# A change to a kernel

A Trainium2 kernel in raw Bass. Each change is traced through the code before it is run; then its result is given, and at the end why.

## The inputs

From the reference program:

~~~python
kernel_name = 'mk_flamingo_gated_d2_seqx_r4_414dc5'
~~~

The reference program's inputs, by name, type and shape:

~~~text
x: float32 [8, 112, 256]
ctx_768: float32 [8, 375, 192]
g_xattn: float32 [2]
g_ffn: float32 [2]
L0_xattn_Wq: float32 [256, 256]
L0_xattn_bq: float32 [256]
L0_xattn_Wk: float32 [192, 256]
L0_xattn_bk: float32 [256]
L0_xattn_Wv: float32 [192, 256]
L0_xattn_bv: float32 [256]
L0_xattn_Wo: float32 [256, 256]
L0_xattn_bo: float32 [256]
L0_ffn_ln_gamma: float32 [256]
L0_ffn_ln_beta: float32 [256]
L0_ffn_abel_w: float32 [256, 256]
L0_ffn_abel_b: float32 [256]
L0_ffn_moe_gate_w: float32 [256, 8]
L0_ffn_moe_gate_b: float32 [8]
L0_ffn_ew1: float32 [8, 256, 512]
L0_ffn_eb1: float32 [8, 512]
L0_ffn_ew2: float32 [8, 512, 256]
L0_ffn_eb2: float32 [8, 256]
L0_ffn_gens: float32 [3, 256, 256]
L0_ffn_gc_w: float32 [512, 1]
L0_ffn_gc_b: float32 [1]
L1_xattn_Wq: float32 [256, 1024]
L1_xattn_Wk: float32 [192, 1024]
L1_xattn_Wv: float32 [192, 1024]
L1_xattn_Wo: float32 [1024, 256]
L1_xattn_bo: float32 [256]
L1_xattn_q_down: float32 [256, 32]
L1_xattn_q_up: float32 [32, 1024]
L1_xattn_q_alpha: float32 [1]
L1_xattn_k_down: float32 [192, 32]
L1_xattn_k_up: float32 [32, 1024]
L1_xattn_k_alpha: float32 [1]
L1_xattn_v_down: float32 [192, 32]
L1_xattn_v_up: float32 [32, 1024]
L1_xattn_v_alpha: float32 [1]
L1_xattn_o_down: float32 [1024, 32]
L1_xattn_o_up: float32 [32, 256]
L1_xattn_o_alpha: float32 [1]
L1_xattn_Wk_ipa: float32 [192, 1024]
L1_xattn_Wv_ipa: float32 [192, 1024]
L1_ffn_Wg_s: float32 [512, 256]
L1_ffn_Wu_s: float32 [512, 256]
L1_ffn_Wd_s: float32 [256, 512]
L1_ffn_Wg: float32 [8, 512, 256]
L1_ffn_Wu: float32 [8, 512, 256]
L1_ffn_Wd: float32 [8, 256, 512]
L1_ffn_Wr: float32 [8, 256]
L1_ffn_rb: float32 [8]
~~~

## The kernel

This version passes the check below. Parts that the changes do not touch are left out, as marked.

~~~python
from contextlib import ExitStack
import concourse.bass as bass
from concourse import mybir
F32 = mybir.dt.float32
F16 = mybir.dt.float16
U32 = mybir.dt.uint32
ALU = mybir.AluOpType
ACT = mybir.ActivationFunctionType
AX = mybir.AxisListType
B, S, C = 8, 112, 256
KV, CKV = 375, 192
H = 16
K2 = CKV - 128
CHUNK = 125
NCH = KV // CHUNK
T = B * S
HT = T // 2
E = 8
FF = 512
NM = FF // 128
WS = 64.0
CLAMP = 10000.0
EPS = 1e-5
IPA = 4
ORG = KV - IPA
RANK = 32
HS = 16.0
OS = 16.0
SQ, DEG = 2, 8
# ... lines 30 to 32 left out
for _n, _l in (("bq", C), ("bo0", C), ("abel_b", C), ("gate_b", E), ("bo1", C), ("rb", E)):
    ROW[_n] = (_at, _l)
    _at += _l
ROWS = _at
PA0 = {"Wq": (0, C), "Wo": (2 * C, C), "abel": (4 * C, C), "gate": (6 * C, E), "router1": (6 * C + 2 * E, E)}
# ... lines 38 to 43 stand in the diff
LN_SMALL = 7
class Layer:
    def __init__(self, index, dim):
        self.index, self.dim = index, dim
        self.width = H * dim
# ... lines 49 to 62 left out
        if index == 0:
            at = {0: 0, 1: 3, 2: 5, 3: 7, 4: 9, 5: 11}
            out_at = {0: 5, 1: 8}
        else:
            at = {n: min(15, n) for n in range(len(self.front))}
            out_at = {0: 4, 1: 5, 2: 11}
        self.steps = [[] for _ in range(H)]
        for n, u in enumerate(self.front):
            self.steps[at[n]].append(("front", u))
        for n, u in enumerate(self.out):
            self.steps[out_at[n]].append(("out", u))
    def units(self, kinds):
        n, found = 0, []
        for h in range(H):
            for kind, u in self.steps[h]:
                if kind in kinds:
                    found.append((h, kind, u, n))
# ... lines 80 to 83 left out
def build(nc, a, out):
    ctx = ExitStack()
    with ctx:
# ... lines 87 to 92 left out
        ZA = sb("Z", [128, B, C])
        Z = ZA[0:S]
# ... lines 95 to 100 left out
        W1 = sb("W1", [128, 2, 8 * 1024], F16)
# ... lines 102 to 107 left out
        SC = flat[0:S, 768:768 + 2 * KV].rearrange("p (a n) -> p a n", a=2)
        OB = flat[0:S, 1536:1536 + 1024]
        PT = flat[0:CHUNK, 2560:2560 + 2 * NCH * S].bitcast(F16)\
# ... lines 111 to 127 left out
        lora_s = sb("lora_s", [128, 4])
# ... lines 129 to 141 left out
        gam = sb("gam", [S, 4, C])
        b1 = sb("b1", [128, E, NM])
        bcur = sb("bcur", [128, 2, NM])
        KI = sb("KI", [128, 2, 8, B * IPA], F16)
# ... lines 146 to 150 left out
        pb = [ctx.enter_context(nc.psum_tensor(f"pb{i}", [128, 512], F32)) for i in range(8)]
        SB_, TB_, OBK, GB = pb[0:2], pb[2:4], pb[4:6], pb[6:8]
        wdB = ZA[:, :, :].rearrange("p b c -> p (b c)")[:, 0:2 * T].rearrange("p (a n) -> p a n", a=2)
        wd_dram = [nc.dram_tensor(f"wd_scratch{l}", [E, 2, HT], F32).ap() for l in range(2)]
        vi_dram = nc.dram_tensor("vi_scratch", [B * IPA, 2, 1024], F16).ap()
        kT = [[KT[:, (2 * p + q) * 3000:(2 * p + q + 1) * 3000].rearrange("p (t k) -> p t k", t=8)
               for q in range(2)] for p in range(2)]
        MW = KT[:, :].rearrange("p (u q n) -> p u q n", u=2, q=2)
# ... lines 159 to 165 stand in the diff
        RT = KF[:, 2, :].rearrange("p (q g k n) -> p q g k n", q=2, g=3, k=2)
        RF = KF[:, 3, :].bitcast(F32).rearrange("p (g k n) -> p g k n", g=3, k=2)
        eyes = qflat[:, 0:(DEG - 1) * 128].rearrange("p (t n) -> p t n", n=128)
        eye = sg[:, :, :].rearrange("p a b -> p (a b)")[:, 0:512]
        def w0(name, q, k):
# ... lines 171 to 177 left out
        names = """x_in small_in ident_set const_set ones_set below_set
            tanh_done lora_scale
            chunk_lora_mm chunk_added chunk_hi chunk_lo
            ln_stats ln_aggr ln_small ln_sqrt ln_norm ln_tmm ln_thi ln_tlo
            ipa_mm ipa_hi ipa_lo ipa_stored ipa_ctx ffn mix halves0 halves1""".split()
        s = {n: sem(n) for n in names}
        s["chunk_in"] = [sem(f"chunk_in{i}") for i in range(STAGES)]
        for L in range(2):
# ... lines 186 to 188 left out
            for n in """m_in0 m_in1 m_hi m_lo u_mm u_act u_wt u_hf u_hi u_lo d_mm wd_mm wd_act wd_lo wd_out
                    w_in0 w_in1 moved rt_mm rt_lg rt_m8 rt_i8 rt_sm rt_wd rt_act f_mm f_act f_dve""".split():
                s[f"{n}_{L}"] = sem(f"{n}_{L}")
# ... lines 192 to 194 left out
        LD = VF[0:3 * RANK, 0:DOWN_N + UP_N]
        LO, at = {}, 0
        for factor, length in (("qd", C), ("kd", 256), ("vd", 256), ("od", 1024),
                               ("qu", 1024), ("ku", 1024), ("vu", 1024), ("ou", C)):
            LO[factor] = at
            at += length
        def lo_(name, c0, n):
            return LD[:, LO[name] + c0:LO[name] + c0 + n]
        chunks0 = [
            (128, PA0_N, a["pa0"], W0[:, 0, :], W0[:, 1, :], []),
            (128, 6 * C, a["kv0"], WKV0[:, 0:3, :].rearrange("p a n -> p (a n)"),
             [(slice(0, 128), 0, 2 * C, WKV0[:, 3, :]),
              (slice(K2, 128), 2 * C, 2 * C, WKV0[K2:128, 1, :]),
              (slice(K2 + 32, K2 + 33), 4 * C, 2 * C, WKV0[K2 + 32:K2 + 33, 2, :])], []),
            (1, ROWS, a["rows"], RW[:, 0, :], RW[:, 1, :], []),
            (E, C, a["eb2"], eb2[:, 0, :], eb2[:, 1, :], []),
        ]
        for k in range(2):
            for g in range(2):
                c0, c1 = g * 4 * KV, (g + 1) * 4 * KV
                low = slice(0, K2 if k else 128)
                chunks0.append((128, 4 * KV, a["ctxT"][k, :, c0:c1], cT[:, 0, k, c0:c1],
                                [(low, 0, 4 * KV, cT[low, 1, k, c0:c1])], []))
        half = UP_N // 2
        lora_cols = [(0, DOWN_N), (DOWN_N, half), (DOWN_N + half, half)]
        LORA_CHUNKS = len(lora_cols)
        chunks1 = []
        for j, (c0, w) in enumerate(lora_cols):
            rows = slice(2 * RANK, 3 * RANK) if j == 0 else slice(RANK, 2 * RANK)
            chunks1.append((3 * RANK, w, a["lora"][:, c0:c0 + w], LD[:, c0:c0 + w],
                            [(rows, 0, w, LD[rows, c0:c0 + w])], []))
        def context_cut(dst, j):
            hi = dst[:, 0, j * 2048:(j + 1) * 2048]
            return hi, [(slice(0, 128), 0, 1024, dst[:, 1, j * 2048:j * 2048 + 1024]),
                        (slice(K2, 128), 1024, 1024, hi[K2:128, 1024:2048])]
        for name, j, kk, cols, dn, up in [("q", 0, 256, 1024, "qd", "qu"), ("k", 1, 256, 1024, "kd", "ku"),
                                          ("v", 2, 256, 1024, "vd", "vu"), ("o", 3, 1024, C, "od", "ou")]:
            lora = []
            for kt in range(kk // 128):
                for c0 in range(0, cols, 512):
                    w = min(512, cols)
# ... lines 236 to 242 stand in the diff
        chunks = chunks0 + chunks1
        lora_before = [sum(len(c[5]) for c in chunks[:n]) for n in range(len(chunks) + 1)]
        def staged(n, c0, w):
            o = (n % STAGES) * CHUNK_N + c0
            return flat[0:chunks[n][0], o:o + w]
        def chunks_sync(sp, first, last):
            for n in range(first, last):
                if n >= STAGES:
                    sp.wait_ge(s["chunk_lo"], n - STAGES + 1)
# ... lines 252 to 300 stand in the diff
            st_, ag_, sm_, nn_ = s["ln_stats"], s["ln_aggr"], s["ln_small"], s["ln_norm"]
            if r:
                dve.wait_ge(nn_, B * r)
            for b in range(B):
                dve.bn_stats(stats[:, b, :], src[:, b, :]).then_inc(st_, 1)
# ... lines 306 to 310 left out
            dve.tensor_scalar(lnc[:, 0, :], mv[:, :, 1], EPS, None, ALU.add).then_inc(sm_, 1)
# ... lines 312 to 318 left out
            dve.tensor_scalar(lnc[:, 5, :], lnc[:, 4, :], -0.5, 1.5, ALU.mult, ALU.add).then_inc(sm_, 1)
# ... lines 320 to 322 left out
            for b in range(B):
                dve.tensor_scalar(dst[:, b, :], src[:, b, :], mv[:, b, 0:1], lnc[:, 6, b:b + 1],
                                  ALU.subtract, ALU.mult).then_inc(nn_, 1)
# ... lines 326 to 329 left out
        def turn_tensor(pe, r, src):
            for n, (k, g) in enumerate(GROUPS):
# ... lines 332 to 334 left out
                for j in range(4):
                    mm = pe.transpose(GB[i % 2][:, j * S:(j + 1) * S], src[:, 4 * g + j, k * 128:(k + 1) * 128],
                                      identf[0:S, 0:S])
                mm.then_inc(s["ln_tmm"], 1)
# ... lines 339 to 354 left out
        def counts(L):
            F, U = len(L.front), len(L.front) + len(L.out)
# ... lines 357 to 359 left out
        def unit_numbers(L, where, bv, bs):
# ... lines 361 to 369 left out
            found, done = [], 0
# ... lines 371 to 374 left out
        def prologue_units(L):
            found, done = [], 0
# ... lines 377 to 380 left out
        def tail_units(L):
            F, U, hiF, hiU = counts(L)
            n0, h0 = 2 * F + (B - 2) * U + len(L.out), 2 * hiF + (B - 2) * hiU + (hiU - hiF)
            found, done = [], 0
# ... lines 385 to 388 left out
        def front_done(L, bv, bs, which):
            F, U, _, _ = counts(L)
            last = {"q": len(L.q_units), "k": len(L.q_units) + len(L.k_units),
# ... lines 392 to 401 left out
        def context_products(w, j, cols, tokens):
            if w is WKV0:
                at = [w[:, n, j * C:(j + 1) * C][:, cols] for n in range(4)]
            else:
                first, second = (w[:, q, j * 2048:(j + 1) * 2048] for q in range(2))
                at = [first[:, 0:1024][:, cols], first[:, 1024:2048][:, cols], first[:, 1024:2048][:, cols],
# ... lines 408 to 410 left out
        def attention_tensor(pe, L):
# ... lines 412 to 419 left out
            def unit(kind, u, n, ns, bv, bs, behind=1):
# ... lines 421 to 423 left out
                if u[0] == "q":
                    for t in range(L.qt):
                        i = 0
                        for k in range(2):
                            for qa, qb in PARTS:
                                mm = pe.matmul(bank[:, t * S:(t + 1) * S], wq(qa, k, u[1] * 4 + t),
# ... lines 430 to 432 left out
                        if l == 0:
                            for q in range(2):
                                mm = pe.matmul(bank[:, t * S:(t + 1) * S], row("bq", q)[:, t * 128:(t + 1) * 128],
                                               ones16[:, 0:S], start=False, stop=(q == 1))
                elif u[0] == "k":
                    pairs = context_products(kv, kj, slice(u[1] * 128, (u[1] + 1) * 128),
                                             lambda q, k: cT[:, q, k, bass.ds(bv * KV, L.keys)])
                    for i, (w, c) in enumerate(pairs):
                        mm = pe.matmul(bank[:, 0:L.keys], w, c, start=(i == 0), stop=(i == 4))
                elif u[0] == "v":
# ... lines 443 to 445 left out
                    for i, (w, c) in enumerate(pairs):
                        mm = pe.matmul(bank[0:m, 0:L.vw], c, w, start=(i == 0), stop=(i == 4))
                elif u[0] == "i":
                    pe.wait_ge(g_free, front_done(L, bv, bs, "q"))
                    for h in range(H):
                        dst = bank[0:S, h * 2 * IPA:(h + 1) * 2 * IPA].rearrange("p (q j) -> p q j", q=2)
                        for qa in range(2):
                            mm = pe.matmul(dst, qz[:, bs % 2, qa, h, :], KI[:, :, h // 2, bass.ds(bv * IPA, IPA)],
                                           start=(qa == 0), stop=(qa == 1))
                elif u[0] == "t":
                    if u[1] == 0:
                        pe.wait_ge(s[f"o_rd{l}"], (bv + 1) * L.groups)
                    for j in range(L.qt):
                        c0 = (u[1] * 4 + j) * 128
                        mm = pe.transpose(bank[:, j * S:(j + 1) * S], OB[:, c0:c0 + 128], identf[0:S, 0:S])
                else:
                    pe.wait_ge(g_free, n - behind + 1)
                    i, last = 0, 3 * L.tiles - 1
# ... lines 464 to 467 left out
                    for q in range(2):
                        mm = pe.matmul(bank[0:S, 0:C], (os16 if l else ones16)[:, 0:S], row(f"bo{l}", q), start=False, stop=(q == 1))
                mm.then_inc(g_mm, 1)
            def scores(bv, bs, h):
# ... lines 472 to 478 left out
                for n, (qa, qb) in enumerate(PARTS):
                    mm = pe.matmul(SB_[st % 2][0:S, 0:L.keys], qz[:, bs % 2, qa, h, :],
                                   kT[bs % 2][qb][:, h // L.per_tile, 0:L.keys], start=(n == 0), stop=(n == 2))
                mm.then_inc(s[f"s_mm{l}"], 1)
            def turn(i, st):
# ... lines 484 to 486 left out
                for c in range(NCH):
                    mm = pe.transpose(TB_[st % 2][0:CHUNK, c * S:(c + 1) * S],
                                      P_[:, st % 2, c * CHUNK:(c + 1) * CHUNK], identf[0:S, 0:S])
                mm.then_inc(s[f"t_mm{l}"], 1)
            def weigh(bv, bs, h):
# ... lines 492 to 500 left out
                for c in range(NCH):
                    for qa in range(2):
                        mm = pe.matmul(psum_out(L, gs, h), PT[:, st % 2, qa, c, :],
# ... lines 504 to 506 left out
            def batch(where, bv, bs):
                todo = unit_numbers(L, where, bv, bs)
                at = {u: ns for _, kind, u, n, ns, _ in todo if kind == "out"}
# ... lines 510 to 543 left out
        def attention_scalar(act, L):
            l = L.index
            g_mm, g_hi = s[f"g_mm{l}"], s[f"g_hi{l}"]
            def unit(kind, u, n, ns, bv, bs):
# ... lines 548 to 560 left out
                elif u[0] == "k":
                    act.activation(kT[bs % 2][0][:, u[1], 0:L.keys], bank[:, 0:L.keys], ACT.Copy,
                                   scale=1.0 / WS).then_inc(g_hi, 1)
# ... lines 564 to 572 left out
            def exps(bv, bs, h):
# ... lines 574 to 579 left out
                src = SC[:, st % 2, :] if l == 0 else SB_[st % 2][0:S, 0:L.keys]
                act.activation(P_[:, st % 2, 0:L.keys], src, ACT.Exp, bias=nm[:, st % 4:st % 4 + 1],
                               scale=1.0 if l else -1.0,
# ... lines 583 to 905 left out
        SUM = [pb[4:6], pb[6:8]]
        def experts_tensor(pe, l, n, stage="rest"):
            def work(kind, ev, es, half):
                if kind == "up":
# ... lines 910 to 912 left out
                    for m in range(NM):
                        for part in range(1 + l):
# ... lines 915 to 918 left out
                            for k in range(2):
                                for qa, qb in PARTS:
                                    c = up_col(l, part, k, m)
                                    mm = pe.matmul(banks[m % len(banks)][:, 0:HT], MW[:, es % 2, qa, c:c + 128],
# ... lines 923 to 928 left out
                elif kind == "down":
                    pe.wait_ge(s[f"u_lo_{l}"], (ev * 2 + half + 1) * NM)
                    for c in range(2):
                        i, last = 0, 3 * NM - 1
                        for k in range(NM):
                            for qa, qb in PARTS:
                                c0 = up_col(l, 2, k, 0) + c * 128
                                mm = pe.matmul(SUM[half][c][:, 0:HT], MW[:, es % 2, qa, c0:c0 + 128],
# ... lines 937 to 940 left out
                    mm.then_inc(s[f"d_mm_{l}"], 1)
            experts(n, work, stage, pe)
        MN = [2048, 3072]
        def experts_scalar(act, l, n, stage):
            def work(kind, ev, es, half):
                if kind == "cut":
                    c = slice(0, 1024) if half == 0 else slice(1024, MN[l])
                    act.wait_ge(s[f"m_in{es % 2}_{l}"], (ev + 2 - es % 2) * 8)
# ... lines 949 to 952 left out
                elif kind == "up":
                    u0, us = (ev * 2 + half) * NM, (es * 2 + half) * NM
                    for m in range(NM):
                        act.wait_ge(s[f"u_mm_{l}"], u0 + m + 1)
                        if us + m >= HB:
                            act.wait_ge(s[f"u_hf_{l}"] if l else s[f"u_lo_{l}"], u0 + m - HB + 1)
# ... lines 959 to 968 left out
        def experts_vector(dve, l, n, stage):
            def work(kind, ev, es, half):
# ... lines 971 to 978 left out
                elif kind == "up":
                    u0, us = (ev * 2 + half) * NM, (es * 2 + half) * NM
                    for m in range(NM):
# ... lines 982 to 988 left out
                        if l == 1:
                            if ns >= HB:
                                dve.wait_ge(s["u_lo_1"], n_ - HB + 1)
# ... lines 992 to 997 left out
                        dve.tensor_copy(HTt[:, half, 0, m, :], hf[:, m % HB, :]).then_inc(s[f"u_hi_{l}"], 1)
                        dve.wait_ge(s[f"u_hi_{l}"], n_ + 1)
                        dve.tensor_tensor(HTt[:, half, 1, m, :], hf[:, m % HB, :], HTt[:, half, 0, m, :],
                                          ALU.subtract).then_inc(s[f"u_lo_{l}"], 1)
# ... lines 1002 to 1007 left out
        def experts_gpsimd(pool, l, n):
            def work(kind, ev, es, half):
                if kind != "up" or es < l:
                    return
                if half == 0:
                    pool.wait_ge(s[f"w_in{es % 2}_{l}"], (ev + 2 - es % 2) * 8 if l == 0 else (ev + es % 2) * 8)
# ... lines 1014 to 1020 left out
        def experts_sync(sp, l, n):
            def weights(e):
                if e >= 2:
                    sp.wait_ge(s[f"u_lo_{l}"], (e - 1) * 2 * NM)
                sp.dma_start(wdB[:, e % 2, :], wd_dram[l][e - l:e - l + 1, :, :].rearrange("a g n -> a (g n)")[0, :]
                             .partition_broadcast(128)).then_inc(s[f"w_in{e % 2}_{l}"], 16)
            for e in range(n):
# ... lines 1028 to 1035 left out
                sp.dma_start(ST[:, e % 2, 0:MN[l]], a[f"moe{l}"][e, :, :]).then_inc(s[f"m_in{e % 2}_{l}"], 16)
                if e >= 2:
                    weights(e)
        def weights_tensor(pe, l):
            pe.wait_ge(s[f"rt_wd_{l}"], 1)
            for g in range(2):
                for j in range(4):
                    mm = pe.transpose(pb[4 + g][0:E, j * S:(j + 1) * S], wd[:, 4 * g + j, :], identf[0:S, 0:S])
                mm.then_inc(s[f"wd_mm_{l}"], 1)
# ... lines 1045 to 1049 left out
        def abel_tensor(pe):
            for b in range(B):
# ... lines 1052 to 1061 left out
                for q in range(2):
                    mm = pe.matmul(GB[b % 2][0:S, 0:C], ones16[:, 0:S], row("abel_b", q), start=False, stop=(q == 1))
                mm.then_inc(s["f_mm_0"], 1)
        def abel_scalar(act):
            for b in range(B):
# ... lines 1067 to 1069 left out
                act.activation(AB[:, b, :], GB[b % 2][0:S, 0:C], ACT.Gelu, scale=1.0 / WS).then_inc(s["f_act_0"], 1)
            act.wait_ge(s["wd_act_0"], 2)
            act.activation(wdT[:, 0, :], wdf[:, :, :].rearrange("p g n -> p (g n)"), ACT.Copy).then_inc(s["wd_act_0"], 1)
# ... lines 1073 to 1091 left out
        def moved_scalar(act):
            act.wait_ge(s["d_mm_0"], 2 * E)
            for k, g in GROUPS:
                act.activation(xT[:, 0, k, g * HT:(g + 1) * HT], SUM[g][k][:, 0:HT], ACT.Copy, scale=1.0 / (WS * HS))\
                   .then_inc(s["ln_thi"], 1)
        def moved_vector(dve):
            for n, (k, g) in enumerate(GROUPS):
                dve.wait_ge(s["ln_thi"], 8 + n + 1)
                dve.scalar_tensor_tensor(xT[:, 1, k, g * HT:(g + 1) * HT], SUM[g][k][:, 0:HT], 1.0 / (WS * HS),
                                         xT[:, 0, k, g * HT:(g + 1) * HT], ALU.mult, ALU.subtract)\
                   .then_inc(s["ln_tlo"], 1)
        RES = flat[:, 0:4 * HT].rearrange("p (g k n) -> p g k n", g=2, k=2)
        def result_vector(dve, g):
            dve.wait_ge(s["d_mm_1"], 2 * E + g + 1)
            for k in range(2):
                dve.tensor_scalar(RES[:, g, k, :], SUM[g][k][:, 0:HT], 1.0 / (WS * HS), None, ALU.mult)\
                   .then_inc(s["moved_1"], 1)
        def result_tensor(pe, g):
# ... lines 1110 to 1112 left out
            for j in range(2):
                for b in range(2):
                    for k in range(2):
                        mm = pe.transpose(pb[2 * g + j][0:S, b * C + k * 128:b * C + (k + 1) * 128],
                                          RES[:, g, k, (2 * j + b) * S:(2 * j + b + 1) * S], identf[:, :])
                mm.then_inc(s["f_mm_1"], 1)
        def result_add_vector(dve, g):
            for j in range(2):
                dve.wait_ge(s["f_mm_1"], 2 * g + j + 1)
                xb = X[:, 4 * g + 2 * j:4 * g + 2 * j + 2, :].rearrange("p b c -> p (b c)")
                dve.scalar_tensor_tensor(xb, pb[2 * g + j][0:S, 0:2 * C], tg[:, 3:4], xb, ALU.mult, ALU.add)\
                   .then_inc(s["ffn"], 1)
        EU = []
        for t in range(DEG - 1, 0, -1):
            EU += [("horner", g, t) for g in range(3)]
        for _ in range(SQ):
# ... lines 1129 to 1134 stand in the diff
        def expm_tensor(pe):
            pe.wait_ge(s["e_lo"], 4)
            pe.wait_ge(s["e_f"], 6)
            for n, (kind, g, t) in enumerate(EU):
                bank = pb[n % 3]
# ... lines 1140 to 1143 left out
                if kind == "turn":
                    last = [i for i, k in enumerate(KEPT) if k < n and EU[k][1] == g][-1]
                    pe.wait_ge(s["e_f"], 6 + last + 1)
                    for c in range(2):
                        for m in range(2):
                            mm = pe.transpose(bank[:, c * 256 + m * 128:c * 256 + (m + 1) * 128],
                                              RF[:, g, m, c * 128:(c + 1) * 128], identf[:, :])
                else:
                    left = BT if kind == "horner" else RT
                    right = 2 if kind == "pair" else g
                    for m in range(2):
                        i = 0
                        for k in range(2):
                            if kind == "horner" and k == 1:
                                c0 = m * 256 + m * 128
                                pe.matmul(bank[:, c0:c0 + 128], eyes[:, 0, :], eyes[:, t - 1, :],
                                          start=False, stop=False)
                            for qa, qb in PARTS:
                                mm = pe.matmul(bank[:, m * 256:(m + 1) * 256], left[:, qa, g, k, m * 128:(m + 1) * 128],
# ... lines 1163 to 1168 stand in the diff
            act.activation(BT[:, 0, :, :, :].rearrange("p g k n -> p g (k n)"), flatg[:, 0, :, :], ACT.Copy,
                           scale=WS / 2 ** SQ).then_inc(s["e_hi"], 1)
            for g in range(3):
                act.wait_ge(s["e_f"], 2 + g + 1)
                act.activation(R16[:, 0, g, :, :], RF[:, g, :, :], ACT.Copy).then_inc(s["e_hi"], 1)
            for n, (kind, g, t) in enumerate(EU):
                act.wait_ge(s["e_mm"], n + 1)
# ... lines 1176 to 1181 stand in the diff
            for k in range(2):
                x = dve.tensor_scalar(eye[:, k * 256 + k * 128:k * 256 + (k + 1) * 128], identf[:, :], WS, None, ALU.mult)
            x.then_inc(s["e_f"], 1)
            dve.wait_ge(s["e_f"], 2)
            dve.wait_ge(s["e_in"], 32)
            for g in range(3):
                dve.scalar_tensor_tensor(RF[:, g, :, :].rearrange("p k n -> p (k n)"), flatg[:, 1, g, :],
                                         WS / 2 ** SQ / DEG, eye, ALU.mult, ALU.add).then_inc(s["e_f"], 1)
            for t in range(1, DEG):
                x = dve.tensor_scalar(eyes[:, t - 1, :], identf[:, :], WS * t, None, ALU.mult)
            x.then_inc(s["e_f"], 1)
            dve.wait_ge(s["e_hi"], 1)
            dve.scalar_tensor_tensor(BT[:, 1, :, :, :].rearrange("p g k n -> p g (k n)"), flatg[:, 0, :, :],
                                     WS / 2 ** SQ, BT[:, 0, :, :, :].rearrange("p g k n -> p g (k n)"),
                                     ALU.mult, ALU.subtract).then_inc(s["e_lo"], 1)
            for g in range(3):
                dve.wait_ge(s["e_hi"], 2 + g)
                dve.tensor_tensor(R16[:, 1, g, :, :], RF[:, g, :, :], R16[:, 0, g, :, :], ALU.subtract)\
                   .then_inc(s["e_lo"], 1)
            for n, (kind, g, t) in enumerate(EU):
                src = pb[n % 3][:, :].rearrange("p (k n) -> p k n", k=2)
                r = 2 if kind == "pair" else g
                dve.wait_ge(s["e_hi"], 4 + n + 1)
                if n in KEPT:
                    dve.wait_ge(s["e_lo"], 4 + n - 2)
                    dve.tensor_scalar(RF[:, g, :, :], src, unit_scale(n), None, ALU.mult).then_inc(s["e_f"], 1)
# ... lines 1208 to 1213 stand in the diff
            for b in range(B):
                if b >= 2:
                    pe.wait_ge(s["f_dve_0"], b - 1)
                i = 0
                for k in range(2):
                    for qa, qb in PARTS:
                        mm = pe.matmul(GB[b % 2][0:S, 0:C], xT[:, qa, k, b * S:(b + 1) * S], R16[:, qb, 2, k, :],
                                       start=(i == 0), stop=(i == 5))
                        i += 1
                mm.then_inc(s["f_mm_0"], 1)
        def gate_abel_vector(dve):
            dve.tensor_tensor(gam[:, 2, :], gam[:, 2, :], gam[:, 3, :], ALU.add).then_inc(s["mix"], 1)
            dve.wait_ge(s["mix"], 1)
            dve.wait_ge(s["f_act_0"], B)
            for b in range(B):
                if b >= HB:
                    dve.wait_ge(s["mix"], 1 + b - HB + 1)
                dve.tensor_tensor_reduce(sg[0:S, b % HB, 0:C], AB[:, b, :], gam[:, 2, :], 1.0, 0.0, ALU.mult,
                                         ALU.add, zz[:, 0, b:b + 1]).then_inc(s["mix"], 1)
        def residual_abel_vector(dve):
            dve.tensor_tensor(Y[:, :, :], Y[:, :, :], AB[:, :, :], ALU.add).then_inc(s["mix"], 1)
            dve.wait_ge(s["mix"], B + 2)
            dve.scalar_tensor_tensor(X[:, :, :].rearrange("p b c -> p (b c)"), Y[:, :, :].rearrange("p b c -> p (b c)"),
                                     tg[:, 1:2], X[:, :, :].rearrange("p b c -> p (b c)"), ALU.mult, ALU.add)\
               .then_inc(s["mix"], 1)
            dve.wait_ge(s["mix"], B + 3)
        def mix_scalar(act):
            act.wait_ge(s["mix"], 2 * B + 4)
            act.activation(zz[:, 1, :], zz[:, 0, :], ACT.Sigmoid, bias=gc_b[:, 0:1], scale=1.0)\
               .then_inc(s["f_act_0"], 1)
        def mix_vector(dve):
# ... lines 1245 to 1251 stand in the diff
                dve.scalar_tensor_tensor(Z[:, b, :], GB[b % 2][0:S, 0:C], 1.0 / WS, AB[:, b, :], ALU.mult,
                                         ALU.subtract).then_inc(s["f_dve_0"], 1)
                if b >= 1:
                    gate(b - 1)
            gate(B - 1)
            dve.wait_ge(s["mix"], done + B)
            dve.tensor_tensor(zz[:, 0, :], zz[:, 0, :], zz[:, 2, :], ALU.add).then_inc(s["mix"], 1)
            dve.wait_ge(s["f_act_0"], B + 1)
            dve.tensor_scalar(zz[:, 2, :], zz[:, 1, :], tg[:, 1:2], None, ALU.mult).then_inc(s["mix"], 1)
            dve.wait_ge(s["mix"], done + B + 2)
            for b in range(B):
                dve.scalar_tensor_tensor(X[:, b, :], Z[:, b, :], zz[:, 2, b:b + 1], X[:, b, :], ALU.mult,
                                         ALU.add).then_inc(s["ffn"], 1)
        FFN0 = 2 + B
# ... lines 1266 to 1269 left out
        def _(sp):
            sp.dma_start(X[:, :, :], a["x"].rearrange("b s c -> s b c")).then_inc(s["x_in"], 16)
            sp.dma_start(tg[:, :], a["gates"].partition_broadcast(S)).then_inc(s["small_in"], 16)
            sp.dma_start(lora_s[:, :], a["alphas"].partition_broadcast(128)).then_inc(s["small_in"], 16)
            sp.dma_start(gam[:, :, :], a["vecs"].partition_broadcast(S)).then_inc(s["small_in"], 16)
            sp.dma_start(b1[:, :, :], a["eb1"]).then_inc(s["small_in"], 16)
            sp.dma_start(gc_b[:, :], a["gc_b"].partition_broadcast(S)).then_inc(s["small_in"], 16)
            chunks_sync(sp, 0, NC0)
# ... lines 1278 to 1283 left out
            if PHASES >= 3:
                sp.wait_ge(s["e_f"], 5)
                sp.wait_ge(s["e_lo"], 1)
                sp.wait_ge(s["chunk_lo"], NC0)
                chunks_sync(sp, NC0, NC1)
                sp.wait_ge(s["ipa_lo"], 3)
                for q, part in enumerate((vi_sb, vi_sb2)):
                    sp.dma_start(vi_dram[:, q, :], part).then_inc(s["ipa_stored"], 16)
# ... lines 1292 to 1298 left out
            if PHASES == 2:
                sp.wait_ge(s["ffn"], FFN0)
            if PHASES == 3:
                sp.wait_ge(s["g_free1"], G_ALL[1])
            if PHASES == 4:
                sp.wait_ge(s["ffn"], FFN0 + 4)
# ... lines 1305 to 1307 left out
        def _(pool):
# ... lines 1309 to 1330 left out
            if PHASES >= 3:
                pool.wait_ge(s["ffn"], FFN0)
# ... lines 1333 to 1337 left out
        def _(act):
# ... lines 1339 to 1341 left out
            chunks_scalar(act, 0, NC0)
            turn_scalar(act, 0)
            attention_scalar(act, layers[0])
            if PHASES >= 2:
                norm_scalar(act, 1)
                norm_scalar(act, 2)
                experts_scalar(act, 0, E, "first")
                turn_scalar(act, 1)
                router_scalar(act, 0)
                abel_scalar(act)
                experts_scalar(act, 0, E, "rest")
                moved_scalar(act)
# ... lines 1354 to 1365 stand in the diff
            if PHASES >= 4:
                norm_scalar(act, 4)
                experts_scalar(act, 1, E + 1, "first")
                turn_scalar(act, 4)
# ... lines 1370 to 1372 left out
        def _(dve):
# ... lines 1374 to 1378 left out
            chunks_vector(dve, 0, NC0)
            turn_vector(dve, 0)
            dve.wait_ge(s["tanh_done"], 1)
            dve.tensor_scalar(tgs[:, 0:1], tg[:, 0:1], 1.0 / WS, None, ALU.mult).then_inc(s["lora_scale"], 1)
            dve.tensor_scalar(tgs[:, 1:2], tg[:, 2:3], 1.0 / (WS * OS), None, ALU.mult).then_inc(s["lora_scale"], 1)
            dve.tensor_scalar(lora_s[:, :], lora_s[:, :], 1.0 / (RANK * WS * WS), None, ALU.mult)\
               .then_inc(s["lora_scale"], 1)
            dve.wait_ge(s["lora_scale"], 3)
            attention_vector(dve, layers[0])
            if PHASES >= 2:
                dve.wait_ge(s["g_free0"], G_ALL[0])
                norm_vector(dve, 1, X, Y)
                norm_vector(dve, 2, Y, Z)
                dve.wait_ge(s["ln_norm"], 3 * B)
                dve.tensor_tensor(Z[:, :, :], Z[:, :, :], bc(gam[:, 0:1, :], [S, B, C]), ALU.mult).then_inc(s["ffn"], 1)
                dve.wait_ge(s["ffn"], 1)
                dve.tensor_tensor(Z[:, :, :], Z[:, :, :], bc(gam[:, 1:2, :], [S, B, C]), ALU.add).then_inc(s["ffn"], 1)
                turn_vector(dve, 1)
                dve.wait_ge(s["ident_set"], 6)
                experts_vector(dve, 0, E, "first")
                router_vector(dve, 0)
                biases_vector(dve)
                experts_vector(dve, 0, E, "rest")
                moved_vector(dve)
                expm_vector(dve)
                mix_vector(dve)
# ... lines 1405 to 1418 stand in the diff
            if PHASES >= 4:
                dve.wait_ge(s["g_free1"], G_ALL[1])
                norm_vector(dve, 4, X, Y)
                turn_vector(dve, 4)
                experts_vector(dve, 1, E + 1, "first")
# ... lines 1424 to 1429 left out
        def _(pe):
# ... lines 1431 to 1434 left out
            pe.wait_ge(s["chunk_lo"], NC0)
# ... lines 1436 to 1438 left out
            if PHASES >= 2:
                pe.wait_ge(s["ffn"], 2)
                turn_tensor(pe, 1, Z)
                router_tensor(pe, 0, 8)
                abel_tensor(pe)
                experts_tensor(pe, 0, E)
                expm_tensor(pe)
                mix_tensor(pe, 12)
            if PHASES >= 3:
# ... lines 1448 to 1455 stand in the diff
                pe.wait_ge(s["ln_tlo"], 16)
                pe.wait_ge(s["ipa_lo"], 3)
                pe.wait_ge(s["const_set"], 1)
                attention_tensor(pe, layers[1])
# ... lines 1460 to 1466 left out
def _layout(inputs, np):
    i = {k: np.asarray(v) for k, v in inputs.items()}
    f = np.float32
    def tiles(w, rows):
        n = w.shape[0] // rows
        return w.reshape(n, rows, -1).transpose(1, 0, 2).reshape(rows, -1)
# ... lines 1473 to 1483 left out
    out = {
# ... lines 1485 to 1489 left out
        "rows": np.concatenate([i["L0_xattn_bq"], i["L0_xattn_bo"], i["L0_ffn_abel_b"], i["L0_ffn_moe_gate_b"],
# ... lines 1491 to 1506 left out
        "lora": np.tile(np.concatenate([down(n) for n in "qkvo"] +
# ... lines 1508 to 1529 left out
~~~

## The check

Each version is built for the chip and then run in the instruction-level simulator with its race detector on. The run must end, and the outputs must be finite and agree with the reference within bounds. A version can fail by a data race, a semaphore race, a deadlock, NaN or inf, wrong values, a read of memory that it has not written, or a refusal by the build. The simulator fills memory that was never written with NaN and refuses most reads of bytes that still belong to an earlier tile.

## Change 1, to the kernel above

~~~diff
--- before.py
+++ after.py
@@ -38,6 +38,7 @@
 PA0_N = 6 * C + 4 * E
 STAGE_N = 3072
 NORM_LAG = (3, 3)
+FIRST_BETWEEN = 3
 HB = 4
 DOWN_N, UP_N = C + 2 * 256 + 1024, 3 * 1024 + C
 STAGES, CHUNK_N = 3, 2048
@@ -159,7 +160,7 @@
         VF = V[:, :, :, :, :].rearrange("p a b c d -> p (a b c d)")
         HTt = VF[:, 0:2 * 2 * NM * HT].rearrange("p (u q m n) -> p u q m n", u=2, q=2, m=NM)
         AB = VF[0:S, 7168:7168 + 2 * B * C].bitcast(F32).rearrange("p (b c) -> p b c", b=B)
-        junk = VF[0:S, 0:2 * B * C].bitcast(F32).rearrange("p (b c) -> p b c", b=B)
+        junk = VF[0:S, 7168 - 2 * HB * C:7168].bitcast(F32).rearrange("p (b c) -> p b c", b=HB)
         KF = KT[:, :].rearrange("p (u n) -> p u n", u=4)
         BT = KF[:, 0, :].rearrange("p (q g k n) -> p q g k n", q=2, g=3, k=2)
         R16 = KF[:, 1, :].rearrange("p (q g k n) -> p q g k n", q=2, g=3, k=2)
@@ -236,7 +237,7 @@
                     lora.append((kt * cols + c0, w, 128, lo_(dn, kt * 128, 128), lo_(up, c0, w), j))
             hi = W1[:, 0, j * 2048:(j + 1) * 2048]
             hi, lo = context_cut(W1, j) if name in "kv" else \
-                (hi, [(slice(0, 128), 0, 2048, W1[:, 1, j * 2048:(j + 1) * 2048])])
+                (hi, [(slice(0, 128), c, 1024, W1[:, 1, j * 2048 + c:j * 2048 + c + 1024]) for c in (0, 1024)])
             chunks1.append((128, 2048, a["w1" + name], hi, lo, lora))
         for j, name in enumerate(("ki", "vi")):
             chunks1.append((128, 2048, a["w1" + name], *context_cut(WI1, j), []))
@@ -252,49 +253,49 @@
                 sp.dma_start(staged(n, 0, chunks[n][1]), chunks[n][2]).then_inc(s["chunk_in"][n % STAGES], 16)
         def chunk_arrived(eng, n):
             eng.wait_ge(s["chunk_in"][n % STAGES], 16 * (n // STAGES + 1))
-        def chunks_tensor(pe, first, last):
+        def lora_product(pe, n, j):
+            c0, w, rows, dn, up, _ = chunks[n][5][j]
+            k = lora_before[n] + j
+            if k == 0:
+                pe.wait_ge(s["chunk_lo"], len(chunks0) + LORA_CHUNKS)
+            if k >= 2:
+                pe.wait_ge(s["chunk_added"], k - 1)
+            pe.matmul(GB[k % 2][0:rows, 0:w], dn, up, start=True, stop=True).then_inc(s["chunk_lora_mm"], 1)
+        def lora_add(dve, n, j):
+            c0, w, rows, dn, up, which = chunks[n][5][j]
+            k = lora_before[n] + j
+            if j == 0:
+                chunk_arrived(dve, n)
+            if k == 0:
+                dve.wait_ge(s["lora_scale"], 3)
+            dve.wait_ge(s["chunk_lora_mm"], k + 1)
+            dve.scalar_tensor_tensor(staged(n, c0, w), GB[k % 2][0:rows, 0:w], lora_s[0:rows, which:which + 1],
+                                     staged(n, c0, w), ALU.mult, ALU.add).then_inc(s["chunk_added"], 1)
+        def cut_hi(act, n):
+            rows, cols, src, hi, lo, lora = chunks[n]
+            chunk_arrived(act, n)
+            if lora:
+                act.wait_ge(s["chunk_added"], lora_before[n + 1])
+            act.activation(hi, staged(n, 0, cols), ACT.Copy,
+                           scale=WS if n not in plain else 1.0).then_inc(s["chunk_hi"], 1)
+        def lo_pieces(n):
+            rows, cols, src, hi, lo, lora = chunks[n]
+            return lo if isinstance(lo, list) else [(slice(0, rows), 0, cols, lo)]
+        def cut_lo(dve, n, j):
+            part, c0, w, dst = lo_pieces(n)[j]
+            if j == 0:
+                dve.wait_ge(s["chunk_hi"], n + 1)
+            x = dve.scalar_tensor_tensor(dst, staged(n, c0, w)[part], WS if n not in plain else 1.0,
+                                         chunks[n][3][part, c0:c0 + w], ALU.mult, ALU.subtract)
+            if j == len(lo_pieces(n)) - 1:
+                x.then_inc(s["chunk_lo"], 1)
+        def chunks_vector(dve, first, last):
             for n in range(first, last):
-                for j, (c0, w, rows, dn, up, _) in enumerate(chunks[n][5]):
-                    k = lora_before[n] + j
-                    if j == 0 and k == 0:
-                        pe.wait_ge(s["chunk_lo"], len(chunks0) + LORA_CHUNKS)
-                    if k >= 2:
-                        pe.wait_ge(s["chunk_added"], k - 1)
-                    pe.matmul(GB[k % 2][0:rows, 0:w], dn, up, start=True, stop=True)\
-                      .then_inc(s["chunk_lora_mm"], 1)
-        def chunks_vector(dve, first, last):
-            def adds(n):
-                rows, lora = chunks[n][0], chunks[n][5]
-                for j, (c0, w, r, dn, up, which) in enumerate(lora):
-                    k = lora_before[n] + j
-                    if j == 0:
-                        chunk_arrived(dve, n)
-                    if k == 0:
-                        dve.wait_ge(s["lora_scale"], 3)
-                    dve.wait_ge(s["chunk_lora_mm"], k + 1)
-                    dve.scalar_tensor_tensor(staged(n, c0, w), GB[k % 2][0:rows, 0:w], lora_s[0:rows, which:which + 1],
-                                             staged(n, c0, w), ALU.mult, ALU.add).then_inc(s["chunk_added"], 1)
-            def cut(n):
-                rows, cols, src, hi, lo, lora = chunks[n]
-                dve.wait_ge(s["chunk_hi"], n + 1)
-                for part, c0, w, dst in lo if isinstance(lo, list) else [(slice(0, rows), 0, cols, lo)]:
-                    x = dve.scalar_tensor_tensor(dst, staged(n, c0, w)[part], WS if n not in plain else 1.0,
-                                                 hi[part, c0:c0 + w], ALU.mult, ALU.subtract)
-                x.then_inc(s["chunk_lo"], 1)
-            for n in range(first, last):
-                if n == first or (chunks[n][5] and not chunks[n - 1][5]):
-                    adds(n)
-                if n + 1 < last and chunks[n][5]:
-                    adds(n + 1)
-                cut(n)
+                for j in range(len(lo_pieces(n))):
+                    cut_lo(dve, n, j)
         def chunks_scalar(act, first, last):
             for n in range(first, last):
-                rows, cols, src, hi, lo, lora = chunks[n]
-                chunk_arrived(act, n)
-                if lora:
-                    act.wait_ge(s["chunk_added"], lora_before[n + 1])
-                act.activation(hi, staged(n, 0, cols), ACT.Copy,
-                               scale=WS if n not in plain else 1.0).then_inc(s["chunk_hi"], 1)
+                cut_hi(act, n)
         plain = set(range(4, 8))
         NC0, NC1 = len(chunks0), len(chunks)
         def norm_vector(dve, r, src, dst):
@@ -1129,6 +1130,23 @@
             EU += [("turn", g, 0) for g in range(3)] + [("square", g, 0) for g in range(3)]
         EU += [("turn", 0, 0), ("turn", 1, 0), ("pair", 1, 0), ("pair", 0, 0)]
         KEPT = [n for n, (kind, g, t) in enumerate(EU) if kind == "square" or (kind == "horner" and t == 1)]
+        F0 = len(chunks0)
+        W1ST, W1END = F0 + LORA_CHUNKS, F0 + LORA_CHUNKS + 4
+        order = [("cut", n, j) for n in range(F0, W1ST) for j in range(len(lo_pieces(n)))]
+        order += [("add", W1ST, j) for j in range(4)]
+        for n in range(W1ST, W1END):
+            adds = [("add", n + 1, j) for j in range(len(chunks[n + 1][5]))]
+            order += adds[0:2] + [("cut", n, 0)] + adds[2:4] + [("cut", n, 1)]
+        BETWEEN = {"tensor": {}, "scalar": {}, "vector": {}}
+        for place, (what, n, j) in enumerate(order, FIRST_BETWEEN):
+            BETWEEN["vector"].setdefault(place, []).append((what, n, j))
+            if what == "add":
+                BETWEEN["tensor"].setdefault(place - 1, []).append((n, j))
+                if j == len(chunks[n][5]) - 1:
+                    BETWEEN["scalar"].setdefault(place + 1, []).append(n)
+        for n in range(F0, W1ST):
+            BETWEEN["scalar"].setdefault(FIRST_BETWEEN - 3 + n - F0, []).append(n)
+        assert FIRST_BETWEEN + len(order) <= len(EU)
         def unit_scale(n):
             kind, g, t = EU[n]
             return {"horner": 1.0 / (WS * max(t, 1)), "turn": 1.0}.get(kind, 1.0 / WS)
@@ -1163,6 +1181,8 @@
                                                R16[:, qb, right, k, :], start=(i == 0), stop=(i == 5))
                                 i += 1
                 mm.then_inc(s["e_mm"], 1)
+                for chunk, j in BETWEEN["tensor"].get(n, []):
+                    lora_product(pe, chunk, j)
         flatg = ST[:, :, 0:3 * 512].rearrange("p a (g n) -> p a g n", g=3)
         def expm_scalar(act):
             act.wait_ge(s["e_in"], 32)
@@ -1176,6 +1196,8 @@
                 act.activation((RT if kind == "turn" else R16)[:, 0, 2 if kind == "pair" else g, :, :],
                                pb[n % 3][:, :].rearrange("p (k n) -> p k n", k=2), ACT.Copy, scale=unit_scale(n))\
                    .then_inc(s["e_hi"], 1)
+                for chunk in BETWEEN["scalar"].get(n, []):
+                    cut_hi(act, chunk)
         def expm_vector(dve):
             dve.memset(eye, 0.0).then_inc(s["e_f"], 1)
             dve.wait_ge(s["e_f"], 1)
@@ -1208,6 +1230,8 @@
                 part = (RT if kind == "turn" else R16)[:, :, r, :, :]
                 dve.scalar_tensor_tensor(part[:, 1, :, :], src, unit_scale(n), part[:, 0, :, :], ALU.mult,
                                          ALU.subtract).then_inc(s["e_lo"], 1)
+                for what, chunk, j in BETWEEN["vector"].get(n, []):
+                    (lora_add if what == "add" else cut_lo)(dve, chunk, j)
         def mix_tensor(pe, turned):
             pe.wait_ge(s["ln_tlo"], turned)
             pe.wait_ge(s["e_lo"], 4 + len(EU))
@@ -1245,7 +1269,9 @@
             done = B + 3
             def gate(b):
                 dve.wait_ge(s["f_dve_0"], b + 1)
-                dve.tensor_tensor_reduce(junk[:, b, :], Z[:, b, :], gam[:, 3, :], 1.0, 0.0, ALU.mult,
+                if b >= HB:
+                    dve.wait_ge(s["mix"], done + b - HB + 1)
+                dve.tensor_tensor_reduce(junk[:, b % HB, :], Z[:, b, :], gam[:, 3, :], 1.0, 0.0, ALU.mult,
                                          ALU.add, zz[:, 2, b:b + 1]).then_inc(s["mix"], 1)
             for b in range(B):
                 dve.wait_ge(s["f_mm_0"], B + b + 1)
@@ -1354,12 +1380,9 @@
                 expm_scalar(act)
                 mix_scalar(act)
             if PHASES >= 3:
-                act.wait_ge(s["ffn"], FFN0)
-                chunks_scalar(act, NC0, NC0 + 2)
                 norm_scalar(act, 3)
-                chunks_scalar(act, NC0 + 2, NC0 + LORA_CHUNKS)
                 turn_scalar(act, 3)
-                chunks_scalar(act, NC0 + LORA_CHUNKS, NC1)
+                chunks_scalar(act, W1END, NC1)
                 ipa_scalar(act)
                 act.wait_ge(s["const_set"], 1)
                 attention_scalar(act, layers[1])
@@ -1405,14 +1428,13 @@
             if PHASES >= 3:
                 dve.wait_ge(s["ffn"], FFN0)
                 norm_vector(dve, 3, X, Y)
-                chunks_vector(dve, NC0, NC0 + LORA_CHUNKS)
                 turn_vector(dve, 3)
                 dve.wait_ge(s["below_set"], 2)
                 for q in range(2):
                     for k in range(2):
                         dve.tensor_copy(ci_sb[:, q, k, :].rearrange("p (b n) -> p b n", b=B), cI[q][k])\
                            .then_inc(s["ipa_ctx"], 1)
-                chunks_vector(dve, NC0 + LORA_CHUNKS, NC1)
+                chunks_vector(dve, W1END, NC1)
                 ipa_vector(dve)
                 dve.wait_ge(s["const_set"], 1)
                 attention_vector(dve, layers[1])
@@ -1448,8 +1470,6 @@
                 pe.wait_ge(s["ln_norm"], 4 * B)
                 turn_tensor(pe, 3, Y)
                 pe.wait_ge(s["ln_tlo"], 16)
-                chunks_tensor(pe, NC0, NC1)
-                pe.wait_ge(s["chunk_added"], lora_before[NC1])
                 pe.wait_ge(s["chunk_lo"], NC1)
                 pe.wait_ge(s["ipa_ctx"], 4)
                 ipa_tensor(pe)
~~~

### Trace

1. Hunks in order.
   - `FIRST_BETWEEN = 3` is a new constant.
   - `junk` shrinks to HB=4 slots and moves to VF columns 5120..7168.
   - The lo cut of the q and o chunks becomes two 1024-column pieces.
   - The chunk functions are split into `lora_product`, `lora_add`, `cut_hi`, `lo_pieces` and `cut_lo`, using `chunk_in`, `chunk_lora_mm`, `chunk_added`, `chunk_hi`, `chunk_lo` and GB = pb[6:8]. `chunks_tensor` is gone.
   - A list `order` and a table `BETWEEN` attach chunk work to the places of the `EU` units.
   - `expm_tensor`, `expm_scalar` and `expm_vector` run that work after each unit.
   - `gate` gets a wait on `mix` and indexes `b % HB`.
   - The phase 3 code of ScalarE, VectorE and TensorE loses the chunks before W1END. ScalarE also loses `act.wait_ge(s["ffn"], FFN0)`, and TensorE loses the `chunk_added` wait.

2. `junk`. LD covers VF columns 0..DOWN_N+UP_N = 1792 + 3328 = 5120. `7168 - 2 * HB * C` = 7168 - 2048 = 5120, and AB starts at 7168. Is there overlap? None: LD, junk and AB are adjacent and disjoint. The size 2048 fp16 = 1024 fp32 = 4 × 256 matches the rearrange. Slot reuse: gate(4) waits `mix` >= done + 1, which is gate(0)'s increment. gate(7) waits done + 4, which is gate(3)'s. Closed.

3. Numbers. chunks0 has 4 + 4 = 8 entries, so F0 = 8. LORA_CHUNKS = 3, so W1ST = 11 and W1END = 15. Chunks 11..14 are q, k, v, o, and 15 and 16 are ki and vi with `[]` as lora. Product counts come from `for kt in range(kk // 128)` and `for c0 in range(0, cols, 512)`: q, k and v give 2 × 2 = 4 each. For o, kk = 1024 and cols = C = 256, so there are 8 values of kt and one c0, with w = 256. That is 8 products, covering 8 × 256 = 2048 columns.

4. lo pieces. Chunks 8, 9 and 10 have one piece each. Chunks 11 to 14 have two each: q and o by the new list, k and v by `context_cut`. So ("cut", n, 0) and ("cut", n, 1) cover all of them.

5. `order` by hand, with places starting at 3. Places 3, 4, 5 hold cuts 8, 9, 10. Places 6..9 hold adds (11, 0..3). For n=11: 10, 11 adds (12,0),(12,1); 12 cut (11,0); 13, 14 adds (12,2),(12,3); 15 cut (11,1). For n=12: 16, 17 adds of 13; 18 cut; 19, 20 adds; 21 cut. For n=13: 22, 23 adds (14,0),(14,1); 24 cut (13,0); 25, 26 adds (14,2),(14,3); 27 cut (13,1). For n=14: chunk 15 has no adds; 28 cut (14,0); 29 cut (14,1). Total 3 + 4 + 18 + 2 = 27.

6. The assert. len(EU) = 7 × 3 + 2 × 6 + 4 = 37, and 3 + 27 = 30 <= 37. The builder's assert does not stop this version.

7. Are (14,4)..(14,7) placed anywhere? `adds` has 8 entries at n=13, but only `adds[0:2]` and `adds[2:4]` enter `order`. Four are dropped. No later call supplies them: VectorE resumes with `chunks_vector(dve, W1END, NC1)`, which only cuts chunks 15 and 16, and TensorE's `chunks_tensor` is removed.

8. ScalarE's table. `if j == len(chunks[n][5]) - 1` adds cut_hi. For 11, 12 and 13 the last j is 3, at places 9, 14 and 20, so cut_hi sits at 10, 15 and 21. For 14 the last j would be 7, which never appears in `order`. Chunk 14 is therefore absent from `BETWEEN["scalar"]`. Chunks 8, 9 and 10 sit at places 0, 1 and 2. During expm `chunk_hi` can reach 8 + 3 + 3 = 14 and no more.

9. Does anything stop the run before place 28? DMA 8 needs `e_f` >= 5, `e_lo` >= 1 and `chunk_lo` >= 8, which VectorE supplies ahead of the EU loop. DMA 11 needs `chunk_lo` >= 9, given at place 3. TensorE's k = 0 product follows unit 5 and waits `chunk_lo` >= 11, given by VectorE after its unit 5, whose matmul precedes the product. k = 2 follows unit 7 and waits `chunk_added` >= 1, from place 6. DMA 14 needs `chunk_lo` >= 12, given at place 15, before its add at 22. These all close.

10. Overlaps in that stretch. Do the GB products collide with moved_vector's reads of SUM[1] = pb[6:8]? The k = 0 product waits for `chunk_lo` 11, raised after moved_vector on VectorE. Its final wait on `ln_thi` also covers ScalarE's reads. GB slot k%2 reuse waits `chunk_added` >= k - 1, the add of k - 2. The EU units use pb[0:3], which are other banks. LD overwrites HTt only after unit 0's matmul. In-order MATMUL completion puts that after the experts' down products. What W1 may share with earlier buffers is in left-out lines and is not guessed at.

11. VectorE at place 28. After unit 28 it runs cut_lo(14, 0), whose `dve.wait_ge(s["chunk_hi"], n + 1)` asks for 15. The value is 14. ScalarE goes on with units 29 and after: unit n waits `e_mm`, and TensorE depends on `e_lo` and `e_f` from VectorE. Even if it got through expm, `mix_scalar` waits `mix` >= 2 * B + 4 = 20, which VectorE supplies in mix_vector after expm_vector. The next cut_hi (chunk 15) comes behind that. VectorE therefore waits on an increment that lies behind its own later work.

12. The other moved pieces. mix_tensor's GB writes come after `e_lo` >= 4 + 37, which follows every placed add. The removed `chunk_added` wait is subsumed by `chunk_lo` >= NC1 for adds that feed cuts. Neither matters once step 11 holds.

13. Weighing. The slice to four adds per chunk misses the eight products of the o chunk, so its hi cut is never issued. The wait for `chunk_hi` >= 15 on VectorE then cannot be met on any schedule. No earlier fault was found in the printed lines. The forecast is a hang at EU unit 28, before any wrong value could reach the output.

Verdict before the run: it deadlocks (chance of passing: 3 in 100).

### Result

The version deadlocked.

~~~text
DeadlockException: Deadlock detected!
simulate(): machine quiescent with 45 timeline(s) still parked — deadlock:
  core 0 I-128: parked on SemWait { wait: SyncWait { sync_type: semaphore, id: 122, ant_name: Some("ipa_lo"), wait_mode: sem_ge_imm, wait_value: Some(3), wait_reg: None }, receive_overhead_ns: 0 }
  core 0 I-1669: parked on SemWait { wait: SyncWait { sync_type: semaphore, id: 236, ant_name: Some("e_mm"), wait_mode: sem_ge_imm, wait_value: Some(33), wait_reg: None }, receive_overhead_ns: 8 }
  core 0 I-387: parked on SemWait { wait: SyncWait { sync_type: semaphore, id: 125, ant_name: Some("ffn"), wait_mode: sem_ge_imm, wait_value: Some(10), wait_reg: None }, receive_overhead_ns: 35 }
[cut]
~~~

## Trying a fix

Steps 7, 8 and 11 found this fault. `ffn` 10 is `FFN0`, raised behind VectorE's wait for `chunk_hi` 15. `e_mm` 33 is ScalarE's wait for unit 32, likely blocked because its bank 32 % 3 = 2 needs VectorE's unit 29. The message is cut.

~~~diff
--- before.py
+++ after.py
@@ -1137,5 +1137,6 @@
         for n in range(W1ST, W1END):
             adds = [("add", n + 1, j) for j in range(len(chunks[n + 1][5]))]
-            order += adds[0:2] + [("cut", n, 0)] + adds[2:4] + [("cut", n, 1)]
+            mid = len(adds) // 2
+            order += adds[:mid] + [("cut", n, 0)] + adds[mid:] + [("cut", n, 1)]
         BETWEEN = {"tensor": {}, "scalar": {}, "vector": {}}
         for place, (what, n, j) in enumerate(order, FIRST_BETWEEN):
~~~

All eight adds of chunk 14 now fill places 22..25 and 27..30, so its hi cut follows unit 31 and its lo cuts follow units 32 and 33. The order grows to 31, and 3 + 31 = 34 fits in 37. `e_lo` 41 still follows the last add, which keeps `mix_tensor` off busy banks. The remaining risk is a sharing of `W1` or the staging memory in left-out lines, which the hang could have hidden; that risk looks small. Chance of passing: 86 in 100.

The patched version passed the check.

The run confirms that chunk 14's four missing adds were the fault and that no second one lay behind it in the check; the patched version was not run on a chip. The patch cures the fault and keeps all work of chunks 8 to 14 between the units. It gives up four spare places: 3 + 31 = 34 of 37. `adds[2:]` in the same line would also place them all. The reason given for unit 32's bank rests on left-out lines.

## Why change 1 failed

The rule that decides the case comes from the code: a consumer's count must be reachable by increments that do not lie behind its own later work. Before the change, `adds(n)` in `chunks_vector` and the loop of `chunks_tensor` both ran over all of `chunks[n][5]`, and `chunks_scalar` cut every chunk of its range, whatever the number of products. A chip would hang too (not run): the Trainium skill's page on debugging hangs names unsatisfiable semaphore waits as a cause.

The trace in hindsight. The forecast was right, and step 11 decided the case, resting on steps 7 and 8, which hold. The message supports a stop after unit 28, so step 9's claim that nothing blocks earlier is borne out. Step 10 left open what `W1` may share with earlier buffers; the patched version cuts chunks 11 to 14 into it between the units, the lo cuts of chunks 13 and 14 at later places than the failing version's, and passes, so the check shows no fault there. Step 12's reading of the removed `chunk_added` wait was not reached in the failing run; the patched version passes without that wait.

To carry over. When a loop over a list is replaced by a hand-built schedule with fixed slices, count the list for every chunk, the odd-shaped one included, and check that the "last item" trigger for the next engine is actually placed.
